# A change to a kernel

A Trainium2 kernel in Tile for eight cores. Each change is traced through the code before it is run; then its result is given, and at the end why.

## The inputs

From the reference program:

~~~python
kernel_name = 'mk_hybrid_d1_jaxref_r8_b95f43'
~~~

The reference program's inputs, by name, type and shape, before any split over the cores:

~~~text
L0_attn_a_x: bfloat16 [16, 256, 128]
L0_attn_a_Wq: bfloat16 [128, 128]
L0_attn_a_Wk: bfloat16 [128, 128]
L0_attn_a_Wv: bfloat16 [128, 128]
L0_attn_a_Wbeta: bfloat16 [64, 128]
L0_attn_a_bbeta: bfloat16 [64]
L0_attn_a_Wmix: bfloat16 [64, 128]
L0_attn_a_bmix: bfloat16 [64]
L0_attn_a_Wout: bfloat16 [128, 128]
L0_attn_a_bout: bfloat16 [128]
L0_attn_a_ln_g: bfloat16 [128]
L0_attn_a_ln_b: bfloat16 [128]
L0_attn_b_Wq: bfloat16 [128, 128]
L0_attn_b_bq: bfloat16 [128]
L0_attn_b_Wk: bfloat16 [128, 8]
L0_attn_b_bk: bfloat16 [8]
L0_attn_b_Wv: bfloat16 [128, 8]
L0_attn_b_bv: bfloat16 [8]
L0_attn_b_Wo: bfloat16 [128, 128]
L0_attn_b_bo: bfloat16 [128]
L0_ffn_Wg: bfloat16 [8, 128, 512]
L0_ffn_Wu: bfloat16 [8, 128, 512]
L0_ffn_Wd: bfloat16 [8, 512, 128]
~~~

## The kernel

This version passes the check below.

~~~python
import numpy as np
import ml_dtypes
from concourse import mybir
from concourse.libnrt import (
    PhysicalAddress,
    get_dma_mask_from_physical,
    logical_to_physical_core_id,
)
F32 = mybir.dt.float32
BF = mybir.dt.bfloat16
AF = mybir.ActivationFunctionType
ALU = mybir.AluOpType
AX = mybir.AxisListType
NEG = -1e30
LIMIT = 74.0
FP = ((0, 1, 2, 4), (2, 4, 6, 7, 13), (2, 4, 6, 7, 13), ())
LAG = 3
TG = (0, 1)
PLAN = (
    "F a F a F a F a F a2 F2 a F a F2 P F2 P F4",
    "F3 B F3 B F B F B f B F B P F2 P F2",
    "F3 B F3 B F B F B f B F B P F2 P F2",
)
AXES = ("core_a", "core_b", "hbm")
def input_shard_spec():
    return {"L0_attn_a_x": (AXES, None, None)}
def _consts():
    bf = ml_dtypes.bfloat16
    r = np.arange(128)
    h4, d4 = r // 4, r % 4
    ident = np.eye(128)
    selq = np.zeros((128, 4, 128))
    for o in range(128):
        d = o % 4
        i = d % 2
        selq[o, i, o] = 1.0
        if d < 2:
            selq[o + 2, 2 + i, o] = -1.0
        else:
            selq[o - 2, 2 + i, o] = 1.0
    selv = np.zeros((128, 4, 128))
    for o in range(128):
        for c in range(4):
            selv[(o // 4) * 4 + c, c, o] = 1.0
    selb = np.zeros((128, 288))
    for o in range(128):
        for m in range(2):
            selb[(o // 4) * 2 + m, m * 128 + o] = 1.0
    for h in range(32):
        selb[64 + 2 * h, 256 + h] = 1.0
        selb[64 + 2 * h + 1, 256 + h] = -1.0
    early = np.concatenate(
        [ident, selq.reshape(128, -1), selv.reshape(128, -1), selb], axis=1
    ).astype(bf)
    numsel = (h4[:, None] == np.arange(32)[None, :]).astype(np.float64)
    mask16 = (r[:, None] // 8 == np.arange(16)[None, :]).astype(np.float64)
    z = np.zeros((128, 128))
    neg = np.where(r[None, :] > r[:, None], NEG, 0.0)
    late = np.concatenate([numsel, mask16, z, neg, neg.T, z], axis=1).astype(bf)
    t = np.arange(256)
    fa = 1.0 / 10000.0 ** (np.arange(2) / 2)
    ang = t[None, :] * fa[:, None]
    ropea = np.concatenate([np.cos(ang), np.sin(ang)], axis=0).reshape(1, -1).astype(bf)
    fb = 1.0 / 10000.0 ** (np.arange(0, 8, 2) / 8)
    angb = t[None, :] * fb[r % 4][:, None]
    sgn = np.where((r % 8) < 4, 1.0, -1.0)[:, None]
    ropeb = np.stack([np.cos(angb) * sgn, np.sin(angb)], axis=1).astype(np.float32)
    return early, late, ropea, ropeb
def kernel(tc, ins, outs):
    nc = tc.nc
    early, late, ropea, ropeb = _consts()
    d_early = nc.inline_tensor(early, name="c_early")
    d_late = nc.inline_tensor(late, name="c_late")
    d_ropea = nc.inline_tensor(ropea, name="c_ropea")
    d_ropeb = nc.inline_tensor(ropeb.reshape(128, 512), name="c_ropeb")
    I = {k[3:]: v for k, v in ins.items()}
    out = outs[0]
    with (
        tc.tile_pool(name="cst", bufs=1) as cst,
        tc.tile_pool(name="act", bufs=1) as act,
        tc.tile_pool(name="sm", bufs=1) as sm,
        tc.tile_pool(name="wk", bufs=1) as wk,
        tc.tile_pool(name="hp", bufs=5) as hp,
        tc.tile_pool(name="ex", bufs=1) as ex,
        tc.tile_pool(name="psg", bufs=2, space=_psum()) as psg,
        tc.tile_pool(name="psu", bufs=2, space=_psum()) as psu,
        tc.tile_pool(name="psa", bufs=1, space=_psum()) as psa,
        tc.tile_pool(name="psw", bufs=3, space=_psum()) as psw,
    ):
        rx = cst.tile([128, 8, 2, 256], BF, name="rx")
        nc.vector.memset(rx[:], 0.0)
        flags = cst.tile([128, 8, 2], BF, name="flags")
        nc.vector.memset(flags[:], 0.0)
        with tc.collective(
            replica_groups=[list(range(8))], shared_outs=[rx[:], flags[:]], sems=5
        ) as cc:
            _body(tc, nc, I, out, cc, rx, flags, cst, act, sm, wk, hp, ex, psg, psu, psa, psw,
                  d_early, d_late, d_ropea, d_ropeb)
def _psum():
    import concourse.bass as bass
    return bass.MemoryType.PSUM
def _body(tc, nc, I, out, cc, rx, flags, cst, act, sm, wk, hp, ex, psg, psu, psa, psw,
          d_early, d_late, d_ropea, d_ropeb):
    V, S, G, T = nc.vector, nc.scalar, nc.gpsimd, nc.tensor
    warm = cst.tile([128, 1], F32, name="warm")
    bcol = cst.tile([128, 1], BF, name="bcol")
    G.memset(warm[:], 0.0)
    x_sb = cst.tile([128, 2, 2, 128], BF, name="x_sb")
    ce = cst.tile([128, 1312], BF, name="ce")
    idt = cst.tile([128, 128], BF, name="idt")
    wnat = cst.tile([128, 5, 128], BF, name="wnat")
    G.memset(bcol[:], 0.0)
    nc.sync.dma_start(out=x_sb[:, 0], in_=I["attn_a_x"][0].rearrange("(p t) f -> p t f", t=2))
    nc.scalar.dma_start(out=idt[:], in_=d_early[:, 0:128])
    nc.sync.dma_start(out=wnat[:, 1, :], in_=I["attn_a_Wk"][:, :])
    nc.scalar.dma_start(out=ce[:, 0:512], in_=d_early[:, 128:640])
    S.activation(out=warm[:], in_=warm[:], func=AF.Exp)
    ra = cst.tile([128, 4, 256], BF, name="ra")
    nc.sync.dma_start(
        out=ra[:].rearrange("p a t -> p (a t)"),
        in_=d_ropea[0, :].partition_broadcast(128),
    )
    nc.sync.dma_start(out=x_sb[:, 1], in_=I["attn_a_x"][1].rearrange("(p t) f -> p t f", t=2))
    nc.sync.dma_start(out=wnat[0:64, 4, :], in_=I["attn_a_Wbeta"][:, :])
    nc.sync.dma_start(out=wnat[64:128, 4, :], in_=I["attn_a_Wmix"][:, :])
    nc.sync.dma_start(out=ce[:, 512:1312], in_=d_early[:, 640:1440])
    nc.sync.dma_start(
        out=bcol[0:64, :], in_=I["attn_a_bbeta"][:].rearrange("(p o) -> p o", o=1)
    )
    nc.sync.dma_start(out=wnat[:, 0, :], in_=I["attn_a_Wq"][:, :])
    nc.sync.dma_start(out=wnat[:, 2, :], in_=I["attn_a_Wv"][:, :])
    cl = cst.tile([128, 560], BF, name="cl")
    nc.sync.dma_start(out=cl[:], in_=d_late[:, :])
    nc.sync.dma_start(out=wnat[:, 3, :], in_=I["attn_a_Wout"][:, :])
    brow = cst.tile([128, 904], BF, name="brow")
    G.memset(brow[:], 0.0)
    row = lambda n: I[n][:].rearrange("(o f) -> o f", o=1)
    nc.sync.dma_start(out=brow[0:1, 840:904], in_=row("attn_a_bmix"))
    nc.sync.dma_start(out=brow[0:1, 512:640], in_=row("attn_a_bout"))
    gB = cst.tile([128, 128], BF, name="gB")
    nc.sync.dma_start(out=gB[:], in_=I["attn_a_ln_g"][:].partition_broadcast(128))
    bB = cst.tile([128, 128], BF, name="bB")
    nc.sync.dma_start(out=bB[:], in_=I["attn_a_ln_b"][:].partition_broadcast(128))
    wg = cst.tile([128, 8, 512], BF, name="wg")
    wu = cst.tile([128, 8, 512], BF, name="wu")
    wd = cst.tile([128, 8, 4, 128], BF, name="wd")
    for q in range(2):
        s = slice(4 * q, 4 * q + 4)
        nc.sync.dma_start(out=wg[:, s, :], in_=I["ffn_Wg"][s].rearrange("e h f -> h e f"))
        nc.sync.dma_start(out=wu[:, s, :], in_=I["ffn_Wu"][s].rearrange("e h f -> h e f"))
        nc.sync.dma_start(
            out=wd[:, s], in_=I["ffn_Wd"][s].rearrange("e (p j) h -> p e j h", j=4)
        )
    nc.sync.dma_start(out=brow[0:1, 0:128], in_=row("attn_b_bq"))
    nc.sync.dma_start(out=brow[0:1, 832:840], in_=row("attn_b_bk"))
    nc.sync.dma_start(out=brow[0:1, 640:768], in_=row("attn_b_bo"))
    nc.sync.dma_start(out=brow[0:1, 768:776], in_=row("attn_b_bv"))
    WB = cst.tile([128, 4, 128], BF, name="WB")
    nc.sync.dma_start(out=WB[:, 0, :], in_=I["attn_b_Wq"][:, :])
    wk8 = cst.tile([128, 16], BF, name="wk8")
    nc.sync.dma_start(out=wk8[:, 0:8], in_=I["attn_b_Wk"][:, :])
    nc.sync.dma_start(out=wk8[:, 8:16], in_=I["attn_b_Wv"][:, :])
    wo = cst.tile([128, 128], BF, name="wo")
    nc.sync.dma_start(out=wo[:], in_=I["attn_b_Wo"][:, :])
    rb = cst.tile([128, 2, 256], F32, name="rb")
    nc.sync.dma_start(out=rb[:].rearrange("p a t -> p (a t)"), in_=d_ropeb[:, :])
    ones = cst.tile([128, 256], BF, name="ones")
    G.memset(ones[:], 1.0)
    nhalf = cst.tile([128, 4], F32, name="nhalf")
    G.memset(nhalf[:], -0.5)
    m16 = cst.tile([128, 16], F32, name="m16")
    blk = cst.tile([128, 128], BF, name="blk")
    ident = idt[:]
    selq = ce[:, 0:512]
    selv = ce[:, 512:1024]
    selb = ce[:, 1024:1312]
    numsel = cl[:, 0:32]
    mask16 = cl[:, 32:48]
    mk = cl[:, 48:304]
    mkT = cl[:, 304:560]
    wqS = cst.tile([128, 4, 128], BF, name="wqS")
    wkS = cst.tile([128, 4, 128], BF, name="wkS")
    wvS = cst.tile([128, 4, 128], BF, name="wvS")
    wbS = cst.tile([128, 288], BF, name="wbS")
    woT = cst.tile([128, 128], BF, name="woT")
    bb = cst.tile([128, 2], F32, name="bb")
    def prep_w(i):
        w, pool, sel = ((wqS, psg, selq), (wkS, psu, selq), (wvS, psg, selv))[i]
        p = pool.tile([128, 512], F32, name="pg" if pool is psg else "pu")
        T.matmul(p[:], lhsT=wnat[:, i, :], rhs=sel, start=True, stop=True)
        S.copy(out=w[:].rearrange("p a b -> p (a b)"), in_=p[:])
    def prep_b():
        p = psu.tile([128, 512], F32, name="pu")
        T.matmul(p[:, 0:288], lhsT=wnat[:, 4, :], rhs=selb, start=True, stop=True)
        S.copy(out=wbS[:], in_=p[:, 0:288])
        p = psu.tile([128, 512], F32, name="pu")
        for m in range(2):
            T.matmul(p[:, m:m + 1], lhsT=selb[:, m * 128:(m + 1) * 128], rhs=bcol[:], start=True, stop=True)
        S.activation(out=bb[:], in_=p[:, 0:2], func=AF.Copy, scale=0.5)
    def prep_o():
        p = psg.tile([128, 512], F32, name="pg")
        T.matmul(p[:, 0:128], lhsT=wnat[:, 3, :], rhs=ident, start=True, stop=True)
        S.activation(out=woT[:], in_=p[:, 0:128], func=AF.Copy, scale=0.5)
        bm = brow[0:1, 840:904].rearrange("o (h m) -> o h m", m=2)
        G.tensor_tensor(out=brow[0:1, 776:808], in0=bm[:, :, 0], in1=bm[:, :, 1], op=ALU.subtract)
    def prep_late():
        hv = lambda ap: ap.rearrange("o (h t d) -> o h t d", t=2, d=4)
        q0, q1 = hv(brow[0:1, 0:128]), hv(brow[0:1, 128:256])
        k0, k1 = hv(brow[0:1, 256:384]), hv(brow[0:1, 384:512])
        bk = brow[0:1, 832:840].rearrange("o (t d) -> o t d", t=2)
        w0, w1, w2, w3 = (hv(WB[:, i, :]) for i in range(4))
        wk_ = wk8[:, 0:8].rearrange("o (t d) -> o t d", t=2)
        G.tensor_copy(out=m16[:], in_=mask16)
        G.tensor_scalar(out=blk[:].rearrange("p (h d) -> p h d", d=8), in0=mask16.unsqueeze(2).to_broadcast([128, 16, 8]),
                        scalar1=float(1 / (LIMIT * np.sqrt(8))), scalar2=None, op0=ALU.mult)
        for t in range(2):
            G.tensor_copy(out=q1[:, :, t, :], in_=q0[:, :, 1 - t, :])
            G.tensor_copy(out=k0[:, :, t, :], in_=bk[:, t, :].unsqueeze(1).to_broadcast([1, 16, 4]))
            G.tensor_copy(out=k1[:, :, t, :], in_=bk[:, 1 - t, :].unsqueeze(1).to_broadcast([1, 16, 4]))
            G.tensor_copy(out=w1[:, :, t, :], in_=w0[:, :, 1 - t, :])
            G.tensor_copy(out=w2[:, :, t, :], in_=wk_[:, t, :].unsqueeze(1).to_broadcast([128, 16, 4]))
            G.tensor_copy(out=w3[:, :, t, :], in_=wk_[:, 1 - t, :].unsqueeze(1).to_broadcast([128, 16, 4]))
    def stats(src, tag):
        st = sm.tile([128, 2, 6], F32, name="st" + tag)
        mv = sm.tile([128, 2, 2], F32, name="mv" + tag)
        for tb in range(2):
            V.bn_stats(out=st[:, tb, :], in_=src[tb])
        for tb in range(2):
            V.bn_aggr(out=mv[:, tb, :], in_=st[:, tb, :])
        rs = sm.tile([128, 2], F32, name="rs" + tag)
        ve = sm.tile([128, 2], F32, name="ve" + tag)
        G.tensor_scalar(out=ve[:], in0=mv[:, :, 1], scalar1=1e-5, scalar2=None, op0=ALU.add)
        G.tensor_tensor(out=rs[:], in0=ve[:], in1=nhalf[:, 0:2], op=ALU.pow)
        return mv, rs
    def ln_T(src, dst, natural, tag, ffn=False):
        with tc.high_priority():
            norm_T(src, stats(src, tag), dst, natural, tag, ffn)
    def norm_T(src, mr, dst, natural, tag, ffn=False):
        mv, rs = mr
        xn = wk.tile([128, 2, 128], BF, name="xn" + tag)
        tp = psg.tile([128, 2, 128], BF, name="pg") if ffn else psw.tile([128, 2, 128], BF, name="pw")
        for tb in range(2):
            V.tensor_scalar(out=xn[:, tb, :], in0=src[tb], scalar1=mv[:, tb, 0:1],
                            scalar2=rs[:, tb:tb + 1], op0=ALU.subtract, op1=ALU.mult)
            T.transpose(tp[:, tb, :], xn[:, tb, :], ident)
        if natural:
            S.copy(out=dst.rearrange("f (p t) -> f t p", t=2), in_=tp[:])
        else:
            S.copy(out=dst.rearrange("f (t p) -> f t p", t=2), in_=tp[:])
    def wtile(shape, dt=F32):
        return psw.tile(shape, dt, name="pw")
    def a_stats(b):
        return stats([x_sb[:, b, tb, :] for tb in range(2)], "a" + str(b))
    def a_norm(b, mr):
        n = str(b)
        xnT = act.tile([128, 256], BF, name="xnT" + n)
        norm_T([x_sb[:, b, tb, :] for tb in range(2)], mr, xnT[:], True, "a" + n)
        P = wk.tile([128, 6, 256], BF, name="P" + n)
        e = wk.tile([128, 2, 256], BF, name="e" + n)
        St = wk.tile([128, 5, 2, 256], BF, name="St" + n)
        xr = wk.tile([128, 4, 256], BF, name="xr" + n)
        beta = wk.tile([128, 2, 256], F32, name="beta" + n)
        return dict(xnT=xnT, n=n, b=b, P=P, beta=beta, St=St, xr=xr, e=e)
    def a_xr(A):
        V.tensor_tensor(out=A["xr"][:], in0=ra[:], in1=A["xnT"][:].unsqueeze(1).to_broadcast([128, 4, 256]), op=ALU.mult)
    def a_beta(A):
        beta = A["beta"]
        bt = psu.tile([128, 2, 256], F32, name="pu")
        for m in range(2):
            T.matmul(bt[:, m, :], lhsT=wbS[:, m * 128:(m + 1) * 128], rhs=A["xnT"][:], start=True, stop=True)
        for m in range(2):
            S.activation(out=beta[:, m, :], in_=bt[:, m, :], func=AF.Tanh, scale=0.5, bias=bb[:, m:m + 1])
    def a_beta2(A):
        beta = A["beta"]
        V.tensor_scalar(out=beta[:], in0=beta[:], scalar1=2 * 0.85 - 1, scalar2=2 * 0.9995 - 1, op0=ALU.max, op1=ALU.min)
        G.tensor_scalar(out=beta[:], in0=beta[:], scalar1=0.5, scalar2=0.5, op0=ALU.mult, op1=ALU.add)
    def a_qk(A, i):
        qk = psg.tile([128, 256], F32, name="pg") if i == 0 else psa.tile([128, 256], F32, name="acc")
        for v in range(4):
            T.matmul(qk[:], lhsT=(wkS, wqS)[i][:, v, :], rhs=A["xr"][:, v, :], start=v == 0, stop=v == 3)
        A["exp"] = S.activation(out=A["e"][:, i, :], in_=qk[:], func=AF.Exp)
        A[i] = qk
    def a_qk2(A, i):
        e, P = A["e"], A["P"]
        V.tensor_scalar(out=e[:, i, :], in0=e[:, i, :], scalar1=1.0, scalar2=None, op0=ALU.min)
        V.scalar_tensor_tensor(out=P[:, 4 + i, :], in0=A[i][:], scalar=1.0, in1=e[:, i, :], op0=ALU.add, op1=ALU.max)
    def a_kv(A, cp):
        P = A["P"]
        vp = psu.tile([128, 2, 256], F32, name="pu") if cp == 0 else psg.tile([128, 2, 256], F32, name="pg")
        for c in range(2):
            T.matmul(vp[:, c, :], lhsT=wvS[:, 2 * cp + c, :], rhs=A["xnT"][:], start=True, stop=True)
        V.tensor_tensor(out=P[:, 2 * cp:2 * cp + 2, :], in0=vp[:],
                        in1=P[:, 4, :].unsqueeze(1).to_broadcast([128, 2, 256]), op=ALU.mult)
    def a_xb(A):
        xb = wk.tile([128, 2, 128], F32, name="xb" + A["n"])
        G.tensor_tensor(out=xb[:], in0=x_sb[:, A["b"]], in1=bB[:].unsqueeze(1).to_broadcast([128, 2, 128]), op=ALU.add)
        A["xb"] = xb
    def a_scan(A, c):
        for m in range(2):
            V.tensor_tensor_scan(out=A["St"][:, c, m, :], data0=A["beta"][:, m, :], data1=A["P"][:, c, :],
                                 initial=0.0, op0=ALU.mult, op1=ALU.add)
    def a_main(A, x1):
        n, b, P, xnT, St = A["n"], A["b"], A["P"], A["xnT"], A["St"]
        xb = A["xb"]
        qS = wk.tile([128, 5, 2, 256], BF, name="qS" + n)
        num = wtile([128, 2, 2, 32, 4])
        dm = wtile([128, 2, 3, 32])
        tm = wk.tile([128, 2, 2, 32], F32, name="tm" + n)
        for tb in range(2):
            T.matmul(dm[:, tb, 2, :], lhsT=xnT[:, tb::2], rhs=wbS[:, 256:288], start=True, stop=False)
            T.matmul(dm[:, tb, 2, :], lhsT=ones[:, 0:128], rhs=brow[:, 776:808], start=False, stop=True)
        for m in range(2):
            S.activation(out=tm[:, :, m, :], in_=dm[:, :, 2, :], func=AF.Tanh, scale=0.5 if m == 0 else -0.5)
        for c in (4, 0, 1, 2, 3):
            if c != 4:
                a_scan(A, c)
            eng = V if b == 1 or c in (4, 3) else G
            eng.tensor_tensor(out=qS[:, c], in0=St[:, c],
                              in1=P[:, 5, :].unsqueeze(1).to_broadcast([128, 2, 256]), op=ALU.mult)
            for tb in range(2):
                for m in range(2):
                    o = dm[:, tb, m, :] if c == 4 else num[:, tb, m, :, c]
                    T.matmul(o, lhsT=qS[:, c, m, tb::2], rhs=numsel, start=True, stop=True)
            if c == 4:
                w = wk.tile([128, 2, 2, 32], F32, name="w" + n)
                V.tensor_scalar(out=w[:], in0=dm[:, :, 0:2, :], scalar1=1e-6, scalar2=None, op0=ALU.add)
                V.reciprocal(out=w[:], in_=w[:])
                V.scalar_tensor_tensor(out=w[:], in0=tm[:], scalar=1.0, in1=w[:], op0=ALU.add, op1=ALU.mult)
            yield
        yield
        ym = wk.tile([128, 2, 2, 128], BF, name="ym" + n)
        V.tensor_tensor(out=ym[:].rearrange("p a m (h c) -> p (a m h) c", c=4),
                        in0=num[:].rearrange("p a m h c -> p (a m h) c"),
                        in1=w[:].rearrange("p a m h -> p (a m h)").unsqueeze(2).to_broadcast([128, 128, 4]),
                        op=ALU.mult)
        yt = wtile([128, 2, 128])
        for tb in range(2):
            for m in range(2):
                T.matmul(yt[:, tb, :], lhsT=ym[:, tb, m, :], rhs=ident, start=m == 0, stop=m == 1)
        yT = wk.tile([128, 2, 128], BF, name="yT" + n)
        S.copy(out=yT[:], in_=yt[:])
        yield
        z = wtile([128, 2, 128])
        for tb in range(2):
            T.matmul(z[:, tb, :], lhsT=yT[:, tb, :], rhs=woT[:], start=True, stop=False)
            T.matmul(z[:, tb, :], lhsT=ones[:, 0:128], rhs=brow[:, 512:640], start=False, stop=False)
            T.matmul(z[:, tb, :], lhsT=xnT[:, tb::2], rhs=ident, start=False, stop=True)
        mv, rs = stats([z[:, tb, :] for tb in range(2)], "z" + n)
        t1 = wk.tile([128, 2, 128], F32, name="t1" + n)
        for tb in range(2):
            V.scalar_tensor_tensor(out=t1[:, tb, :], in0=z[:, tb, :], scalar=mv[:, tb, 0:1], in1=gB[:],
                                   op0=ALU.subtract, op1=ALU.mult)
            V.scalar_tensor_tensor(out=x1[:, tb, :], in0=t1[:, tb, :], scalar=rs[:, tb:tb + 1], in1=xb[:, tb, :],
                                   op0=ALU.mult, op1=ALU.add)
    def f_pre(b, xin, tag, box):
        src = [xin[:, tb, :] for tb in range(2)]
        xfT = act.tile([128, 256], BF, name=f"xfT{tag}{b}")
        with tc.high_priority():
            mr = stats(src, f"{tag}{b}")
        yield
        with tc.high_priority():
            norm_T(src, mr, xfT[:], False, f"{tag}{b}", True)
        box.append(xfT)
        yield
    pend = []
    tanh_mode = []
    def flush(n):
        while len(pend) > n:
            pend.pop(0)()
    def f_steps(xfT, xin, xout, pool_steps):
        acc = [None]
        def down(i, hh):
            e, jp = divmod(i, 2)
            if i == 0:
                acc[0] = psa.tile([128, 2, 128], F32, name="acc")
            for jj in range(2):
                for tb in range(2):
                    T.matmul(acc[0][:, tb, :], lhsT=hh[:, jj, tb, :], rhs=wd[:, e, 2 * jp + jj, :],
                             start=(i == 0 and jj == 0 and tb == 0),
                             stop=(i == 15 and jj == 1), skip_group_check=True)
            if i == 15:
                V.tensor_tensor(out=xout[:], in0=acc[0][:], in1=xin[:], op=ALU.add)
        ready = []
        def fm():
            for i in range(16):
                e, jp = divmod(i, 2)
                g = psg.tile([128, 512], F32, name="pg")
                u = psu.tile([128, 512], F32, name="pu")
                for jj in range(2):
                    j = 2 * jp + jj
                    T.matmul(g[:, jj * 256:(jj + 1) * 256], lhsT=wg[:, e, j::4], rhs=xfT[:], start=True, stop=True)
                for jj in range(2):
                    j = 2 * jp + jj
                    T.matmul(u[:, jj * 256:(jj + 1) * 256], lhsT=wu[:, e, j::4], rhs=xfT[:], start=True, stop=True)
                ready.append((i, g, u))
                yield
        def fa():
            while True:
                i, g, u = ready.pop(0)
                hh = hp.tile([128, 2, 2, 128], BF, name="hh")
                hf = hh[:].rearrange("p a b c -> p (a b c)")
                if tanh_mode:
                    th = hp.tile([128, 512], F32, name="th")
                    S.activation(out=th[:], in_=g[:], func=AF.Tanh, scale=0.5)
                    V.scalar_tensor_tensor(out=th[:], in0=th[:], scalar=1.0, in1=g[:], op0=ALU.add, op1=ALU.mult)
                    V.scalar_tensor_tensor(out=hf, in0=th[:], scalar=0.5, in1=u[:], op0=ALU.mult, op1=ALU.mult)
                    pend.append(lambda i=i, hh=hh: down(i, hh))
                    flush(LAG)
                    yield
                    if i == 15:
                        return
                    continue
                sg = hp.tile([128, 512], BF, name="sg")
                S.activation(out=sg[:], in_=g[:], func=AF.Silu)
                if i in pool_steps:
                    us = hp.tile([128, 512], BF, name="us")
                    S.copy(out=us[:], in_=u[:])
                    G.tensor_tensor(out=hf, in0=us[:], in1=sg[:], op=ALU.mult)
                else:
                    V.tensor_tensor(out=hf, in0=u[:], in1=sg[:], op=ALU.mult)
                pend.append(lambda i=i, hh=hh: down(i, hh))
                flush(LAG)
                yield
                if i == 15:
                    return
        return fm(), fa()
    over = sm.tile([128, 2], F32, name="over")
    def attn_b(b, xin, xout):
        n = str(b)
        xbT = act.tile([128, 256], BF, name="xbT" + n)
        src = [xin[:, tb, :] for tb in range(2)]
        with tc.high_priority():
            mr = stats(src, "b" + n)
        yield
        with tc.high_priority():
            norm_T(src, mr, xbT[:], True, "b" + n)
        yield
        rot = {}
        pqs = {}
        def proj(i):
            pq = wtile([128, 2, 256])
            for j in range(2):
                T.matmul(pq[:, j, :], lhsT=WB[:, 2 * i + j, :], rhs=xbT[:], start=True, stop=False)
                T.matmul(pq[:, j, :], lhsT=brow[:, (2 * i + j) * 128:(2 * i + j + 1) * 128], rhs=ones[:],
                         start=False, stop=True)
            pqs[i] = pq
        def rope(i):
            tr = wk.tile([128, 2, 256], F32, name=f"tr{i}" + n)
            V.tensor_tensor(out=tr[:], in0=pqs[i][:], in1=rb[:], op=ALU.mult)
            ro = wk.tile([128, 256], BF, name=f"ro{i}" + n)
            V.tensor_tensor(out=ro[:], in0=tr[:, 0, :], in1=tr[:, 1, :], op=ALU.add)
            rot[i] = ro
        proj(1)
        proj(0)
        sq = wk.tile([128, 2, 256], BF, name="sq" + n)
        for i in (1, 0):
            S.activation(out=sq[:, i, :], in_=pqs[i][:, 0, :], func=AF.Square)
        va = wk.tile([128, 2, 9], BF, name="va" + n)
        vp = wtile([128, 2, 8])
        for kb in range(2):
            T.matmul(vp[:, kb, :], lhsT=xbT[:, kb * 128:(kb + 1) * 128], rhs=wk8[:, 8:16], start=True, stop=False)
            T.matmul(vp[:, kb, :], lhsT=ones[:, 0:128], rhs=brow[:, 768:776], start=False, stop=True)
        G.memset(va[:], 1.0)
        rope(1)
        nrm = wtile([128, 2, 256])
        T.matmul(nrm[:], lhsT=blk[:], rhs=sq[:], start=True, stop=True)
        rope(0)
        mx = sm.tile([128, 2], F32, name="mx" + n)
        V.tensor_reduce(out=mx[:], in_=nrm[:], axis=AX.X, op=ALU.max)
        V.tensor_scalar(out=over[:, b:b + 1], in0=mx[:, 0:1], scalar1=mx[:, 1:2], scalar2=1.0, op0=ALU.mult, op1=ALU.max)
        mf = sm.tile([128, 16], F32, name="mf" + n)
        V.reciprocal(out=mx[:, 0:1], in_=over[:, b:b + 1])
        V.tensor_scalar(out=mf[:], in0=m16[:], scalar1=mx[:, 0:1], scalar2=None, op0=ALU.mult)
        V.tensor_copy(out=va[:, :, 0:8], in_=vp[:])
        qr, kr = rot[0], rot[1]
        yield
        qm = wk.tile([128, 16, 256], BF, name="qm" + n)
        PT = [wk.tile([128, 16, 256], BF, name="PT0" + n), wk.tile([128, 16, 128], BF, name="PT1" + n)]
        o = wtile([128, 2, 16, 9])
        def expand(g):
            for h in range(4 * g, 4 * g + 4):
                V.tensor_scalar(out=qm[:, h, :], in0=qr[:], scalar1=mf[:, h:h + 1], scalar2=None, op0=ALU.mult)
        todo = []
        def pv(h):
            for qb in range(2):
                for kb in range(qb + 1):
                    l = PT[0][:, h, qb * 128:(qb + 1) * 128] if kb == 0 else PT[1][:, h, :]
                    T.matmul(o[:, qb, h, :], lhsT=l, rhs=va[:, kb, :], start=kb == 0, stop=kb == qb)
        expand(0)
        for g in range(4):
            for x, (kb, t) in enumerate(((1, g), (0, 2 * g), (0, 2 * g + 1))):
                nq = 256 - 128 * kb
                nh = 512 // nq
                hs = slice(t * nh, (t + 1) * nh)
                sp = wtile([128, nh, nq])
                T.matmul(sp[:], lhsT=kr[:, kb * 128:(kb + 1) * 128], rhs=qm[:, hs, 128 * kb:256], start=True, stop=True)
                S.activation(out=PT[kb][:, hs, :], in_=sp[:], func=AF.Exp, scale=float(1 / np.sqrt(8)))
                d = PT[kb][:, hs, 0:128]
                G.affine_select(out=d, in_=d, pattern=[[0, nh], [1, 128]], compare_op=ALU.is_ge, fill=0.0,
                                base=0, channel_multiplier=-1)
                if x == 0 and g < 3:
                    expand(g + 1)
                if todo:
                    pv(todo.pop(0))
                    if x == 2:
                        pv(todo.pop(0))
            if g in TG:
                tanh_mode.append(1)
                fact()
                fmm()
                tanh_mode.pop()
            elif g == 3:
                fmm()
            todo.extend(range(4 * g, 4 * g + 4))
        while todo:
            pv(todo.pop(0))
        rc = sm.tile([128, 2, 16], F32, name="rc" + n)
        V.reciprocal(out=rc[:], in_=o[:, :, :, 8])
        on = wk.tile([128, 2, 128], BF, name="on" + n)
        V.tensor_tensor(out=on[:].rearrange("p a (h d) -> p (a h) d", d=8),
                        in0=o[:].rearrange("p a h d -> p (a h) d")[:, :, 0:8],
                        in1=rc[:].rearrange("p a h -> p (a h)").unsqueeze(2).to_broadcast([128, 32, 8]), op=ALU.mult)
        yield
        ot = wtile([128, 2, 128], BF)
        for qb in range(2):
            T.transpose(ot[:, qb, :], on[:, qb, :], ident)
        oT = wk.tile([128, 256], BF, name="oT" + n)
        S.copy(out=oT[:].rearrange("p (a b) -> p a b", a=2), in_=ot[:])
        yield
        pr = wtile([128, 2, 128])
        for tb in range(2):
            T.matmul(pr[:, tb, :], lhsT=oT[:, tb::2], rhs=wo[:], start=True, stop=False)
            T.matmul(pr[:, tb, :], lhsT=ones[:, 0:128], rhs=brow[:, 640:768], start=False, stop=True)
        V.tensor_tensor(out=xout[:], in0=pr[:], in1=xin[:], op=ALU.add)
        yield
    count = sm.tile([1, 1], mybir.dt.int32, name="count")
    safe = sm.tile([128, 2], BF, name="safe")
    def share():
        V.tensor_scalar(out=safe[:], in0=over[:], scalar1=1.0, scalar2=None, op0=ALU.is_equal)
        cc.remote_dma_broadcast_einops(flags[:], safe[:], remote_sem=cc.sems[2], repeat="R p f -> S p R f")
    def guard():
        cc.wait_inc(cc.sems[2], 16, acquire=[flags[:]])
        p = wtile([1, 16])
        T.matmul(p[:], lhsT=ones[:, 0:1], rhs=flags[:].rearrange("p r b -> p (r b)"), start=True, stop=True)
        with nc.allow_low_precision(reason="whole numbers up to 2048"):
            V.tensor_reduce(out=count[:], in_=p[:], axis=AX.X, op=ALU.add)
    def exact(b, xin, xmid, xout):
        src = [xin[:, tb, :] for tb in range(2)]
        xbT = ex.tile([128, 256], BF, name="e_xbT")
        ln_T(src, xbT[:], True, "e_b")
        rot = []
        for i in range(2):
            pq = wtile([128, 2, 256])
            for j in range(2):
                T.matmul(pq[:, j, :], lhsT=WB[:, 2 * i + j, :], rhs=xbT[:], start=True, stop=False)
                T.matmul(pq[:, j, :], lhsT=brow[:, (2 * i + j) * 128:(2 * i + j + 1) * 128], rhs=ones[:],
                         start=False, stop=True)
            tr = ex.tile([128, 2, 256], F32, name="e_tr")
            V.tensor_tensor(out=tr[:], in0=pq[:], in1=rb[:], op=ALU.mult)
            ro = ex.tile([128, 256], BF, name=f"e_ro{i}")
            V.tensor_tensor(out=ro[:], in0=tr[:, 0, :], in1=tr[:, 1, :], op=ALU.add)
            rot.append(ro)
        qr, kr = rot
        va = ex.tile([128, 2, 9], BF, name="e_va")
        vp = wtile([128, 2, 8])
        for kb in range(2):
            T.matmul(vp[:, kb, :], lhsT=xbT[:, kb * 128:(kb + 1) * 128], rhs=wk8[:, 8:16], start=True, stop=False)
            T.matmul(vp[:, kb, :], lhsT=ones[:, 0:128], rhs=brow[:, 768:776], start=False, stop=True)
        V.memset(va[:], 1.0)
        V.tensor_copy(out=va[:, :, 0:8], in_=vp[:])
        qm = wk.tile([128, 16, 256], BF, name="qm0")
        for h in range(16):
            V.tensor_scalar(out=qm[:, h, :], in0=qr[:], scalar1=m16[:, h:h + 1], scalar2=None, op0=ALU.mult)
        nm = ex.tile([128, 2, 128], BF, name="e_nm")
        V.memset(nm[:], 0.0)
        mx = sm.tile([128, 2, 16], F32, name="e_mx")
        for qb in range(2):
            nk = 128 * (qb + 1)
            nh = 512 // nk
            for t in range(16 // nh):
                sp = wtile([128, nh, nk])
                for i in range(nh):
                    T.matmul(sp[:, i, :], lhsT=qm[:, t * nh + i, qb * 128:(qb + 1) * 128], rhs=kr[:, 0:nk],
                             start=True, stop=True)
                sc = ex.tile([128, nh, nk], F32, name="e_sc")
                S.copy(out=sc[:], in_=sp[:])
                G.affine_select(out=sc[:], in_=sc[:], pattern=[[0, nh], [-1, nk]], compare_op=ALU.is_ge, fill=NEG,
                                base=128 * qb, channel_multiplier=1)
                V.tensor_reduce(out=mx[:, qb, t * nh:(t + 1) * nh], in_=sc[:], axis=AX.X, op=ALU.max)
        V.tensor_scalar(out=nm[:, :, 0:16], in0=mx[:], scalar1=-1.0, scalar2=None, op0=ALU.mult)
        nt = wtile([128, 2, 128], BF)
        for qb in range(2):
            T.transpose(nt[:, qb, :], nm[:, qb, :], ident)
        nmT = ex.tile([128, 256], BF, name="e_nmT")
        S.copy(out=nmT[:].rearrange("p (a b) -> p a b", a=2), in_=nt[:])
        PT = [wk.tile([128, 16, 256], BF, name="PT00"), wk.tile([128, 16, 128], BF, name="PT10")]
        for kb in range(2):
            nq = 256 - 128 * kb
            nh = 512 // nq
            for t in range(16 // nh):
                hs = slice(t * nh, (t + 1) * nh)
                sp = wtile([128, nh, nq])
                T.matmul(sp[:], lhsT=ident, rhs=mkT[:, 0:nq].unsqueeze(1).to_broadcast([128, nh, nq]),
                         start=True, stop=True, skip_group_check=True)
                T.matmul(sp[:], lhsT=kr[:, kb * 128:(kb + 1) * 128], rhs=qm[:, hs, 128 * kb:256],
                         start=False, stop=False, skip_group_check=True)
                for i in range(nh):
                    h = t * nh + i
                    T.matmul(sp[:, i, :], lhsT=ident[:, h:h + 1].to_broadcast([128, 128]), rhs=nmT[:, 128 * kb:256],
                             start=False, stop=True, skip_group_check=True)
                S.activation(out=PT[kb][:, hs, :], in_=sp[:], func=AF.Exp, scale=float(1 / np.sqrt(8)))
        o = wtile([128, 2, 16, 9])
        for qb in range(2):
            for h in range(16):
                for kb in range(qb + 1):
                    l = PT[0][:, h, qb * 128:(qb + 1) * 128] if kb == 0 else PT[1][:, h, :]
                    T.matmul(o[:, qb, h, :], lhsT=l, rhs=va[:, kb, :], start=kb == 0, stop=kb == qb)
        rc = sm.tile([128, 2, 16], F32, name="e_rc")
        V.reciprocal(out=rc[:], in_=o[:, :, :, 8])
        on = ex.tile([128, 2, 128], BF, name="e_on")
        V.tensor_tensor(out=on[:].rearrange("p a (h d) -> p (a h) d", d=8),
                        in0=o[:].rearrange("p a h d -> p (a h) d")[:, :, 0:8],
                        in1=rc[:].rearrange("p a h -> p (a h)").unsqueeze(2).to_broadcast([128, 32, 8]), op=ALU.mult)
        ot = wtile([128, 2, 128], BF)
        for qb in range(2):
            T.transpose(ot[:, qb, :], on[:, qb, :], ident)
        oT = ex.tile([128, 256], BF, name="e_oT")
        S.copy(out=oT[:].rearrange("p (a b) -> p a b", a=2), in_=ot[:])
        pr = wtile([128, 2, 128])
        for tb in range(2):
            T.matmul(pr[:, tb, :], lhsT=oT[:, tb::2], rhs=wo[:], start=True, stop=False)
            T.matmul(pr[:, tb, :], lhsT=ones[:, 0:128], rhs=brow[:, 640:768], start=False, stop=True)
        V.tensor_tensor(out=xmid[:], in0=pr[:], in1=xin[:], op=ALU.add)
        xfT = ex.tile([128, 256], BF, name="e_xfT")
        ln_T([xmid[:, tb, :] for tb in range(2)], xfT[:], False, "e_f")
        fm, fa = f_steps(xfT, xmid, xout, ())
        for _ in range(16):
            next(fm)
            next(fa)
        flush(0)
    orow = out[:, :, :].rearrange("(r b) (p t) f -> b p r (t f)", b=2, t=2)
    def send(b, ob, sem):
        src = ob[:].rearrange("p t f -> p (t f)")
        nc.sync.dma_start(out=orow[b][:, 0, :], in_=src)
        for arm in tc.SwitchCoreId([mybir.EngineType.Pool], n=256):
            base = arm.logical - arm.logical % 8
            rank = arm.logical % 8
            dst = logical_to_physical_core_id(base, arm.node_id_4 & 1, trn_type="TRN2")
            if rank == 0:
                cc.wait_entry_barrier(synchronizes=[rx[:]])
                total = 0
                for r in range(1, 8):
                    ph = logical_to_physical_core_id(base + r, arm.node_id_4 & 1, trn_type="TRN2")
                    total += bin(get_dma_mask_from_physical(ph, dst)).count("1")
                cc.wait_inc(sem, total, acquire=[rx[:]])
            else:
                pa = PhysicalAddress.from_phys(dst, node_id=arm.node_id_4)
                cc.remote_dma(rx[:, rank, b, :], src, remote_sem=sem, pid=pa.pnc, routing_id=pa.rid,
                              dma_engine_mask=get_dma_mask_from_physical(arm.pa.phys, dst))
        nc.sync.dma_start(out=orow[b][:, 1:8, :], in_=rx[:, 1:8, b, :])
    xt = {}
    for n in range(1, 4):
        for b in range(2):
            xt[n, b] = act.tile([128, 2, 128], F32, name=f"x{n}_{b}")
    obs = [act.tile([128, 2, 128], BF, name=f"ob{b}") for b in range(2)]
    def run(it):
        for _ in it:
            pass
    E = mybir.EngineType
    with tc.manual_schedule(engines={E.Pool}):
        with tc.manual_schedule(engines={E.DVE, E.PE, E.Activation}):
            r0 = a_stats(0)
            prep_w(1)
            A0 = a_norm(0, r0)
            r1 = a_stats(1)
            prep_b()
            a_xr(A0)
            a_beta(A0)
            a_qk(A0, 0)
            A1 = a_norm(1, r1)
            a_beta2(A0)
            a_qk2(A0, 0)
            prep_w(0)
            a_scan(A0, 4)
            a_qk(A0, 1)
            a_qk2(A0, 1)
            prep_w(2)
            a_kv(A0, 0)
            a_kv(A0, 1)
            prep_o()
        a_xb(A0)
        a_xb(A1)
        a_xr(A1)
        a_beta(A1)
        a_qk(A1, 0)
        a_qk(A1, 1)
        with tc.issue_after(A1["exp"].ins):
            S.activation(out=warm[:], in_=warm[:], func=AF.Silu)
        it = a_main(A0, xt[1, 0])
        for _ in range(5):
            next(it)
        a_beta2(A1)
        prep_late()
        run(it)
        boxes = [[], [], [], []]
        run(f_pre(0, xt[1, 0], "f", boxes[0]))
        a_qk2(A1, 0)
        a_scan(A1, 4)
        a_qk2(A1, 1)
        a_kv(A1, 0)
        a_kv(A1, 1)
    fin = (xt[1, 0], xt[1, 1], xt[3, 0], xt[3, 1])
    fout = (xt[2, 0], xt[2, 1], obs[0], obs[1])
    mm, aa = [], []
    def fmm():
        while True:
            if not mm or mm[-1] is None:
                k = len(aa)
                if k == 4 or not boxes[k]:
                    return
                m, f = f_steps(boxes[k][0], fin[k], fout[k], FP[k])
                if mm:
                    mm.pop()
                mm.append(m)
                aa.append(f)
            try:
                next(mm[-1])
                return
            except StopIteration:
                mm[-1] = None
    def fact():
        while True:
            try:
                next(cur[0])
                return
            except StopIteration:
                acur[0] += 1
                cur[0] = aa[acur[0]]
    def chain(*gs):
        for g in gs:
            yield from g
    gens = {
        "a": a_main(A1, xt[1, 1]),
        "P": chain(f_pre(1, xt[1, 1], "f", boxes[1]), f_pre(0, xt[3, 0], "g", boxes[2]),
                   f_pre(1, xt[3, 1], "g", boxes[3])),
        "B": chain(attn_b(0, xt[2, 0], xt[3, 0]), attn_b(1, xt[2, 1], xt[3, 1])),
    }
    def play(plan):
        for k in plan.split():
            for _ in range(int(k[1:]) if len(k) > 1 else 1):
                if k[0] in "Ff":
                    fact()
                    if k[0] == "F":
                        fmm()
                else:
                    next(gens[k[0]], None)
    with tc.manual_schedule(engines={E.PE, E.Activation}):
        fmm()
        acur, cur = [0], [aa[0]]
        play(PLAN[0])
        with tc.manual_schedule(engines={E.DVE}):
            play(PLAN[1])
            play(PLAN[2])
            share()
            play("F8")
            guard()
            play("F8")
            flush(0)
    for b in range(2):
        send(b, obs[b], cc.sems[b])
    flag = nc.values_load(count[:], min_val=0, max_val=2048)
    with tc.If(flag < 2048):
        for b in range(2):
            exact(b, xt[2, b], xt[3, b], obs[b])
            send(b, obs[b], cc.sems[3 + b])
~~~

## The check

Each version is built for the chip and then run in the instruction-level simulator with its race detector on. The run must end, and the outputs must be finite and agree with the reference within bounds. A version can fail by a data race, a semaphore race, a deadlock, NaN or inf, wrong values, a read of memory that it has not written, or a refusal by the build. The simulator fills memory that was never written with NaN and refuses most reads of bytes that still belong to an earlier tile. Tile gives a tile its slot at its first write; tiles of one tag take their slots in the order in which the code first writes them, while other ready work may be reordered; a deadlock over slots is found when the kernel is built.

## Change 1, to the kernel above

~~~diff
--- before.py
+++ after.py
@@ -88,18 +88,20 @@
         tc.tile_pool(name="psw", bufs=3, space=_psum()) as psw,
     ):
         rx = cst.tile([128, 8, 2, 256], BF, name="rx")
-        nc.vector.memset(rx[:], 0.0)
+        nc.vector.memset(rx[:, 0, 0, 0:2], 0.0)
+        rx2 = cst.tile([128, 8, 2, 256], BF, name="rx2")
+        nc.vector.memset(rx2[:, 0, 0, 0:2], 0.0)
         flags = cst.tile([128, 8, 2], BF, name="flags")
         nc.vector.memset(flags[:], 0.0)
         with tc.collective(
-            replica_groups=[list(range(8))], shared_outs=[rx[:], flags[:]], sems=5
+            replica_groups=[list(range(8))], shared_outs=[rx[:], rx2[:], flags[:]], sems=5
         ) as cc:
-            _body(tc, nc, I, out, cc, rx, flags, cst, act, sm, wk, hp, ex, psg, psu, psa, psw,
+            _body(tc, nc, I, out, cc, rx, rx2, flags, cst, act, sm, wk, hp, ex, psg, psu, psa, psw,
                   d_early, d_late, d_ropea, d_ropeb)
 def _psum():
     import concourse.bass as bass
     return bass.MemoryType.PSUM
-def _body(tc, nc, I, out, cc, rx, flags, cst, act, sm, wk, hp, ex, psg, psu, psa, psw,
+def _body(tc, nc, I, out, cc, rx, rx2, flags, cst, act, sm, wk, hp, ex, psg, psu, psa, psw,
           d_early, d_late, d_ropea, d_ropeb):
     V, S, G, T = nc.vector, nc.scalar, nc.gpsimd, nc.tensor
     warm = cst.tile([128, 1], F32, name="warm")
@@ -555,7 +557,7 @@
                 T.matmul(pq[:, j, :], lhsT=WB[:, 2 * i + j, :], rhs=xbT[:], start=True, stop=False)
                 T.matmul(pq[:, j, :], lhsT=brow[:, (2 * i + j) * 128:(2 * i + j + 1) * 128], rhs=ones[:],
                          start=False, stop=True)
-            tr = ex.tile([128, 2, 256], F32, name="e_tr")
+            tr = wk.tile([128, 2, 256], F32, name="tr00")
             V.tensor_tensor(out=tr[:], in0=pq[:], in1=rb[:], op=ALU.mult)
             ro = ex.tile([128, 256], BF, name=f"e_ro{i}")
             V.tensor_tensor(out=ro[:], in0=tr[:, 0, :], in1=tr[:, 1, :], op=ALU.add)
@@ -582,7 +584,7 @@
                 for i in range(nh):
                     T.matmul(sp[:, i, :], lhsT=qm[:, t * nh + i, qb * 128:(qb + 1) * 128], rhs=kr[:, 0:nk],
                              start=True, stop=True)
-                sc = ex.tile([128, nh, nk], F32, name="e_sc")
+                sc = wk.tile([128, nh, nk], F32, name="tr10")
                 S.copy(out=sc[:], in_=sp[:])
                 G.affine_select(out=sc[:], in_=sc[:], pattern=[[0, nh], [-1, nk]], compare_op=ALU.is_ge, fill=NEG,
                                 base=128 * qb, channel_multiplier=1)
@@ -639,7 +641,7 @@
             next(fa)
         flush(0)
     orow = out[:, :, :].rearrange("(r b) (p t) f -> b p r (t f)", b=2, t=2)
-    def send(b, ob, sem):
+    def send(b, ob, sem, rx):
         src = ob[:].rearrange("p t f -> p (t f)")
         nc.sync.dma_start(out=orow[b][:, 0, :], in_=src)
         for arm in tc.SwitchCoreId([mybir.EngineType.Pool], n=256):
@@ -767,9 +769,9 @@
             play("F8")
             flush(0)
     for b in range(2):
-        send(b, obs[b], cc.sems[b])
+        send(b, obs[b], cc.sems[b], rx)
     flag = nc.values_load(count[:], min_val=0, max_val=2048)
     with tc.If(flag < 2048):
         for b in range(2):
             exact(b, xt[2, b], xt[3, b], obs[b])
-            send(b, obs[b], cc.sems[3 + b])
+            send(b, obs[b], cc.sems[3 + b], rx2)
~~~

### Trace

1. The hunks, in order.
 - The full memset of `rx` becomes `nc.vector.memset(rx[:, 0, 0, 0:2], 0.0)`. A new cst tile `rx2` of the same shape gets the same two-element memset.
 - `shared_outs` gains `rx2[:]`, and `_body` gains the argument.
 - In `exact`, `tr` moves from ex tag `e_tr` to wk tag `tr00`.
 - In `exact`, `sc` moves from ex tag `e_sc` to wk tag `tr10`.
 - `send` takes `rx` as a parameter.
 - The first sends pass `rx`, with `cc.sems[0]` and `cc.sems[1]`. The sends under `tc.If` pass `rx2`, with `cc.sems[3]` and `cc.sems[4]`.

2. Names and threading. The call and the definition of `_body` both read `rx, rx2, flags` in the same position. Inside `send` the parameter shadows the outer name, so the entry barrier, the acquire, the remote destination and the output read all follow it. All four call sites with `rx` or `rx2` have four arguments. The semaphores stay five, indexed 0 to 4. This closes.

3. Second transfer. Could a peer's second write overtake rank 0's read of the first? Before the change both sends used `rx[:, rank, b, :]`, and rank 0 reads it with `in_=rx[:, 1:8, b, :]`. Now the second lands in `rx2`, so rank 0's read of `rx` and a peer's second write share no bytes. Each semaphore is waited on once, `cc.wait_inc(sem, total, ...)`, with its own `sem`. Increments of the first and second sends cannot meet one wait. This closes, and the hunk separates accesses that previously shared memory.

4. Memset against remote writes. The memset touches row 0, bytes 0 to 3 of each partition. Remote writes go to rows 1 to 7. They are disjoint, and the entry barrier still covers the whole tile. Two bf16 elements on VectorE into SBUF start on an aligned address, so the operand is legal. This closes.

5. wk tag `tr00`. In `attn_b(0)`, `name=f"tr{i}" + n` with i = 0 and n = "0" gives `tr00`, shape [128, 2, 256] F32, 2048 bytes. In `exact` the new tile has the same shape. Per call it is written at i = 0, read by the add into `e_ro0`, written again at i = 1 and read into `e_ro1`. wk has one buffer, and each earlier tile's last reader precedes the next first write in code, so no cycle arises. The second `exact` call follows the same order.

6. wk tag `tr10`. It comes from i = 1, n = "0", also 2048 bytes. For qb = 0, nk = 128, nh = 4: 4·128·4 = 2048 bytes over four trips. For qb = 1, nk = 256, nh = 2: 2·256·4 = 2048 bytes over eight trips. Each trip is written by `S.copy`, altered in place by `affine_select`, then read by `tensor_reduce`. Both operands of `affine_select` are in SBUF, so GpSimd's use is legal. `attn_b(0)`'s last reader of this tag is the rope add, well before. The reuse closes.

7. Space, in bytes per partition with 32-byte padding.
 - cst: `rx`, `rx2`, `wg`, `wu`, `wd` give 5·8192 = 40960. The rest (`ce` 2624, `ra` 2048, `rb` 2048, `brow` 1824, `wnat` 1280, `cl` 1120, `x_sb` 1024, eight weights of 1024 or smaller, constants) come to 18944. Sum 59904.
 - act: 22 half-KiB units, 11264.
 - sm: twelve statistics sets at 160 = 1920, plus 800, 2720.
 - wk: 106624, of which `qm` 16384, `PT0` 16384, `PT1` 8192, `St` 10240, `qS` 10240, `tr` 8192, `xn` 5120.
 - hp: 5·(1024 + 2048 + 1024 + 1024) = 25600.
 - ex: 4160 after losing 4096.
 
 The total is 210272. The Trainium skill's SBUF page gives about 208 KiB usable, so about 2,600 bytes remain. Without the two tag moves it would be 214368, over the limit. It fits, provided the collective reserves less than that; the printed lines do not show what it reserves.

8. Who writes rows 1 to 7 of `rx`? Question: does every core that reads them have a writer? The read is `nc.sync.dma_start(out=orow[b][:, 1:8, :], in_=rx[:, 1:8, b, :])`, placed after the `for arm in tc.SwitchCoreId(...)` loop at function level. It belongs to no arm, so all eight cores run it.

9. On rank 0 the writers are the seven peers: `cc.remote_dma(rx[:, rank, b, :], ...)` with `dst` computed from `base`, the group's logical core 0. Rank 0 waits with `acquire=[rx[:]]`, so its rows 1 to 7 are written before the read.

10. On rank 3, as a middle case, the arm sends to rank 0 only. Nobody has rank 3 as `dst`, since `dst` is always `base`. The sole local write to its `rx` is `rx[:, 0, 0, 0:2]`. Its read for b = 0 covers rows 1 to 7, 256 elements each, 1792 elements per partition, none written. For b = 1 the same holds. Ranks 1 and 7 are identical. Before the change the full memset supplied zeros for exactly these reads.

11. Does anything shield that read? The `rank == 0` test does not enclose it. Listing `rx` in `shared_outs` writes no bytes in the printed lines. The values reach `out` on ranks 1 to 7. Those ranks' outputs held zeros in rows 1 to 7 before, so the comparison with the reference evidently rests on rank 0. The read itself still happens, and the check names a read of memory the version has not written as a failure.

12. The conditional path. `rx2` has the same gap on ranks 1 to 7, reached only when `flag < 2048`. `flags` keeps its full memset and is not affected.

13. Weighing. Reuse of `tr00` and `tr10`, the space and the `rx2` separation hold. The one certain fault is that seven cores read unwritten rows of `rx` in the first `send`, on every schedule. The memory holds NaN there, so NaN is the next symptom. The never-written read comes first. The remaining doubt is whether a plain copy on cores whose result is not compared is caught. The forecast is a failure on the read of unwritten `rx`.

Verdict before the run: it reads memory that it has not written, or goes out of bounds (chance of passing: 36 in 100).

### Result

The version read memory that it had not written, or went out of bounds.

~~~text
concourse.bass_interp.WorkerFailure: Worker process crashed during simulation: 8 (exit code 1)
Worker 8 raised RuntimeError: Attempt to read data for sbuf tensor rx_124 (id: 6) accessed memory that's uninitialized
~~~

## Trying a fix

Step 10 found this: `rx_124` is the tile `rx`, and the uninitialized access is the `rx[:, 1:8, b, :]` read outside rank 0, after the memset shrank. Full memsets supply those rows; `rx2`, step 12's gap, needs the same.

~~~diff
--- before.py
+++ after.py
@@ -89,7 +89,7 @@
     ):
         rx = cst.tile([128, 8, 2, 256], BF, name="rx")
-        nc.vector.memset(rx[:, 0, 0, 0:2], 0.0)
+        nc.vector.memset(rx[:], 0.0)
         rx2 = cst.tile([128, 8, 2, 256], BF, name="rx2")
-        nc.vector.memset(rx2[:, 0, 0, 0:2], 0.0)
+        nc.vector.memset(rx2[:], 0.0)
         flags = cst.tile([128, 8, 2], BF, name="flags")
         nc.vector.memset(flags[:], 0.0)
~~~

Both tiles are zeroed in full before `tc.collective` opens, so every rank's output read finds written bytes. The patch adds no tile; the failing version was already built and reached simulation, so space holds. The memsets now overlap rows 1 to 7 that peers write, which the entry barrier must order, as it did for `rx` originally. The remaining risk is that ordering for `rx2` under `tc.If`, or a fault in the reused `tr00` and `tr10` tags. Chance of passing: 88 in 100.

The patched version passed the check.

The run confirms that both full clears together pass the check; the patched version was not run on a chip. The patch cures the fault: ranks 1 to 7 copy zeros again. It gives up the two-element memsets, but keeps `rx2` separate and both tag moves. The `rx2` clear was not tested alone, and the result does not show whether the `tc.If` body was executed.

## Why change 1 failed

The check's rule on never-written memory decides the case: every byte that a core copies must have been written, by that core or by a peer, even where the result may not matter. Before change 1, `nc.vector.memset(rx[:], 0.0)` protected these lines on all eight cores. On a chip (not run) ranks 1 to 7 would copy leftover SBUF bytes into their outputs; rank 0's path is untouched. Whether those other outputs matter is not printed.

The trace in hindsight. Steps 8 to 10 decided it. The message settles step 13's doubt about whether a plain copy is caught.

Step 2, "All four call sites", is false: `send` has two call sites, each run for two values of `b`.

The `rx2` gap of step 12 is absent from the patched version.

To carry over. When a full clear of a receive buffer is trimmed, list for each core who writes every byte that its later reads cover. A read placed after per-core arms also runs on the cores that receive nothing.
